# A change to a kernel

A Trainium2 kernel in raw Bass. Each change is traced through the code before it is run; then its result is given, and at the end why.

## The inputs

From the reference program:

~~~python
kernel_name = 'mk_adaln_d2_jaxref_r8_93f8ba'
~~~

The reference program's inputs, by name, type and shape:

~~~text
L0_attn_x: float32 [8, 512, 128]
L0_attn_Wq: float32 [128, 128]
L0_attn_bq: float32 [128]
L0_attn_Wk: float32 [128, 8]
L0_attn_bk: float32 [8]
L0_attn_Wv: float32 [128, 8]
L0_attn_bv: float32 [8]
L0_attn_Wo: float32 [128, 128]
L0_attn_bo: float32 [128]
L0_ffn_wg: float32 [128, 8]
L0_ffn_w1: float32 [8, 128, 512]
L0_ffn_b1: float32 [8, 512]
L0_ffn_w2: float32 [8, 512, 128]
L0_ffn_b2: float32 [8, 128]
L0_c: float32 [8, 128]
L0_wmod: float32 [128, 768]
L1_attn_qkv_w: float32 [384, 128]
L1_attn_temperature: float32 [16, 1, 1]
L1_attn_proj_w: float32 [128, 128]
L1_attn_proj_b: float32 [128]
L1_ffn_wqkv: float32 [2, 128, 1536]
L1_ffn_q_scale: float32 [2, 64]
L1_ffn_k_scale: float32 [2, 64]
L1_ffn_wo: float32 [2, 512, 128]
L1_ffn_ln_g: float32 [2, 128]
L1_ffn_ln_b: float32 [2, 128]
L1_ffn_w1: float32 [2, 128, 682]
L1_ffn_b1: float32 [2, 682]
L1_ffn_w2: float32 [2, 341, 128]
L1_ffn_b2: float32 [2, 128]
L1_c: float32 [8, 128]
L1_wmod: float32 [128, 768]
~~~

## The kernel

This version passes the check below. Parts that the changes do not touch are left out, as marked.

~~~python
import math
from contextlib import ExitStack, contextmanager
import numpy as np
import concourse.bass as bass
from concourse import mybir
F32 = mybir.dt.float32
BF16 = mybir.dt.bfloat16
I32 = mybir.dt.int32
ALU = mybir.AluOpType
ACT = mybir.ActivationFunctionType
AX = mybir.AxisListType
P = 128
B, N, C = 8, 512, 128
NT = B * N
H, D = 16, 8
# ... lines 16 to 24 left out
E, F = 8, 512
CAP = NT * 5 // 4 // E
PAIRS, HD = 4, 64
# ... lines 28 to 34 left out
class Program:
    def __init__(self, nc, ctx, ins):
        self.nc, self.ctx, self.ins, self.sems = nc, ctx, ins, {}
# ... lines 38 to 40 left out
    def sb(self, name, shape, dt=F32):
        self.count += 1
        return self.held[-1].enter_context(self.nc.sbuf_tensor(f"{name}_sb{self.count}", shape, dt))
# ... lines 44 to 49 left out
    def sem(self, name):
        if name not in self.sems:
            self.sems[name] = self.ctx.enter_context(self.nc.semaphore(name))
        return self.sems[name]
    def dram(self, name, shape, dt=F32):
        return self.nc.dram_tensor(name, shape, dt, kind="Internal").ap()
def setup(g):
    nc, ins = g.nc, g.ins
    g.pair = [g.ctx.enter_context(nc.psum_tensor(f"banks{i}", [P, 2, 512], F32)) for i in range(4)]
    g.bank = [g.pair[i // 2][:, i % 2, :] for i in range(8)]
    g.ident = g.sb("ident", [P, P])
# ... lines 61 to 69 left out
    ld, prod = g.sem("setup_loaded"), g.sem("mod_products")
    v, ex = g.sem("setup_vector"), g.sem("exp_of_c")
    with nc.Block() as block:
        @block.sync
        def _(sp):
            for dst, src in ((g.ident[:, :], ins["ident"]), (g.mean_w[:, :], ins["mean_w"]),
                             (g.maskf[:, :, :], ins["masks"]),
                             (cT[:, :, :], ins["cT"]), (wmod[:, :, :], ins["wmod"])):
                sp.dma_start(dst, src).then_inc(ld, 16)
        @block.scalar
        def _(act):
            act.wait_ge(ld, 80)
            act.activation(sil[:, :, :], cT[:, :, :], ACT.Exp, scale=-1.0).then_inc(ex, 1)
        @block.tensor
        def _(pe):
            pe.wait_ge(ld, 80)
            pe.wait_ge(v, 5)
            for layer in range(2):
                for j in range(6):
                    at = 16 * j + 8 * layer
                    mm = pe.matmul(g.bank[0][:, at:at + B], wmod[:, layer, j * C:(j + 1) * C],
                                   sil[:, layer, :], start=(layer + j == 0), stop=True, skip_group_check=True)
            mm.then_inc(prod, 1)
# ... lines 93 to 118 left out
def setup_projection(g):
# ... lines 120 to 147 left out
    g.ns = {n: g.sem("n_" + n) for n in (
        "x_loaded0", "x_loaded1", "mean", "xc", "sq", "var", "veps", "rstd", "spread", "rstd_psum", "xh", "h")}
    g.ps = {n: g.sem("p_" + n) for n in (
# ... lines 151 to 155 left out
        def _(sp):
            for dst, src in ((g.wq[:, :, :, :], g.ins["wqkv"]), (g.pcol[:, 0:5], g.ins["pcol"]),
                             (g.rope[:, :, :], g.ins["rope"]), (g.bv[:, :], g.ins["bv"])):
                sp.dma_start(dst, src).then_inc(s["setup"], 16)
        @block.gpsimd
        def _(pool):
            pool.memset(g.ones_w[:, :], 1.0)
            pool.memset(g.minus_half[:, :], -0.5).then_inc(s["part3"], 2)
            pool.memset(g.vpad[:, :, :, :], 0.0).then_inc(s["v_padded"], 1)
            pool.wait_ge(s["v_padded"], 1)
            pool.memset(g.vpad[:, :, :, D:2 * D], 1.0)
        @block.vector
        def _(dve):
            dve.wait_ge(s["setup"], 64)
            dve.reciprocal(g.pcol[:, 5:6], g.pcol[:, 4:5]).then_inc(s["setup_dve"], 1)
            dve.wait_ge(s["setup_dve"], 1)
            dve.tensor_scalar(g.pcol[:, 5:6], g.pcol[:, 5:6], 1.0 / D, None, ALU.mult)
# ... lines 173 to 201 left out
        mm = pe.matmul(g.bank[1][:, c:c + 1], g.sq[:, c * P:(c + 1) * P], g.mean_w[:, 0:1],
                       start=True, stop=True, skip_group_check=True)
    mm.then_inc(s["var"], 1)
def norm_epsilon(g, dve, m):
# ... lines 206 to 208 left out
    dve.tensor_scalar(g.nvar[:, :], g.bank[1][:, 0:CH], LN_EPS, None, ALU.add).then_inc(s["veps"], 1)
# ... lines 210 to 224 left out
        mm = pe.matmul(g.bank[1][:, c * P:(c + 1) * P], g.nspread[:, c, :], g.ident[:, :],
                       start=True, stop=True, skip_group_check=True)
    mm.then_inc(s["rstd_psum"], 1)
def norm_finish(g, dve, m, slot, scale, shift, col, readers):
# ... lines 229 to 233 left out
    for sem, value in readers:
        dve.wait_ge(sem, value)
# ... lines 236 to 238 left out
def project(g, layer, x):
# ... lines 240 to 244 left out
    with nc.Block() as block:
        @block.sync
        def _(sp):
            def batch(it, slot, last):
                if not isinstance(it, int):
                    sp.wait_ge(g.ns["xc"], it + (base + 1))
                    norm_load(g, sp, it + (base + 2), slot, x[it + (2 - lo)])
                sp.wait_ge(s["v_stored"], it * 17 + 1)
                sp.dma_start(g.v_dram[it].rearrange("c p m -> p c m"),
                             g.vpad[:, :, :, :].rearrange("p c h w -> p c (h w)")).then_inc(s["v_stored"], 16)
                for w in range(2):
                    sp.wait_ge(s["part3"], it * 2 + w + 3)
                    for part in range(PARTS):
                        sp.dma_start(g.qk_dram[it, w, :, part].rearrange("u d h n -> u (d h) n"),
                                     g.parts[:, w, part, :]).then_inc(s["parts_stored"], 16)
            for slot in range(2):
                norm_load(g, sp, lo + base + slot, slot, x[slot])
            paired(sp, lo, hi, batch)
            sp.wait_ge(s["parts_stored"], hi * 2 * PARTS * 16)
            sp.wait_ge(s["v_stored"], hi * 17)
# ... lines 265 to 380 left out
        def _(dve):
            def rotate(it, w, slot):
                dve.wait_ge(s["qk_psum"], it * 4 + 2 * w + 1)
                dve.wait_ge(s["rot"], it * 2)
                dve.scalar_tensor_tensor(out=g.ra[:, w, :], in0=g.bank[2 + 2 * w][:, :],
                                         scalar=g.pcol[:, 2 * w:2 * w + 1], in1=g.rope[:, 0, :],
                                         op0=ALU.add, op1=ALU.mult).then_inc(s["ra"], 1)
                dve.wait_ge(s["qk_psum"], it * 4 + 2 * w + 2)
                dve.scalar_tensor_tensor(out=g.rb[:, w, :], in0=g.bank[3 + 2 * w][:, :],
                                         scalar=g.pcol[:, 2 * w + 1:2 * w + 2], in1=g.rope[:, 1, :],
                                         op0=ALU.add, op1=ALU.mult).then_inc(s["rb"], 1)
# ... lines 392 to 394 left out
                dve.tensor_tensor(g.qk[:, 2 * slot + w, :], g.ra[:, w, :], g.rb[:, w, :], ALU.add).then_inc(s["rot"], 1)
# ... lines 396 to 461 left out
def setup_attention(g):
# ... lines 463 to 483 left out
    g.as_ = {n: g.sem("a_" + n) for n in (
# ... lines 485 to 487 left out
    g.loaded = [g.sem(f"a_loaded{i}") for i in range(UNITS)]
    g.attention_setups += 1
    n_setup = g.attention_setups
    with nc.Block() as block:
        @block.sync
        def _(sp):
            sp.dma_start(g.wo[:, :, :], g.ins["wo"]).then_inc(g.as_["setup"], 16)
            sp.dma_start(g.bo[:, :], g.ins["bo"]).then_inc(g.as_["setup"], 16)
            sp.wait_ge(g.as_["setup"], 32 * n_setup)
        @block.gpsimd
        def _(pool):
            pool.memset(g.K[64:RM, :, :, :], 1.0).then_inc(g.as_["ones_set"], 1)
            pool.wait_ge(g.as_["ones_set"], n_setup)
            pool.memset(g.zero[:, :], 0.0).then_inc(g.as_["zero_set"], 1)
            pool.wait_ge(g.as_["zero_set"], n_setup)
def attend(g, layer, x, x_out):
# ... lines 504 to 522 left out
    with nc.Block() as block:
        @block.sync
        def _(sp):
            def load(i, u, wait_pv=None):
# ... lines 527 to 560 left out
            def batch(i, first, last):
                for q in range(UNITS):
# ... lines 563 to 568 left out
                    if not (first and q == 0):
                        keep(i, q - 1)
                    u = m_unit(q, first, last)
                    if u is not None:
                        move_max(i, u)
                    if q == 0 and not first:
                        pack(i)
                    if q == 3:
                        if not first:
                            store(i)
                        sp.dma_start(g.xres[:, :], x[i - lo]).then_inc(s["x_loaded"], 16)
            for u in range(3):
                load(lo, u)
# ... lines 582 to 589 left out
        def _(pe):
# ... lines 591 to 616 left out
            def b_tile(i, q, k, h):
# ... lines 618 to 624 left out
                elif ring == 0 and (not isinstance(i, int) or i):
# ... lines 626 to 646 left out
            def batch(i, first, last):
                for q in range(UNITS):
                    u, m = a_unit(q, last), m_unit(q, first, last)
                    for k in range(CH):
                        for h in range(UH):
# ... lines 652 to 658 left out
                            elif h == 3 and not (first and q == 0):
                                pv(i, q - 1, CH - 1)
                            if (q, k, h) == (2, 0, 2) and not first:
# ... lines 662 to 671 left out
        def _(act):
            def exp(i, q, k, h):
# ... lines 674 to 676 left out
                if h == 0 and (q or not isinstance(i, int) or i):
# ... lines 678 to 689 left out
            def batch(i, first, last):
                for q in range(UNITS):
                    m = m_unit(q, first, last)
                    for k in range(CH):
                        for h in range(UH):
                            exp(i, q, k, h)
                            if (k, h) == (1, 1) and not (first and q == 0):
# ... lines 697 to 704 left out
        def _(pool):
            def split_max(i, u):
# ... lines 707 to 710 left out
                pool.tensor_tensor(g.mcols[:, :, 0, :], m, g.zero[:, 0:per].rearrange("p (k h) -> p k h", h=UH),
                                   ALU.add).then_inc(s["mpart1"], 1)
# ... lines 713 to 715 left out
                pool.tensor_tensor(g.mcols[:, :, 1, :], g.mres[:, :, :],
                                   g.zero[:, 0:per].rearrange("p (k h) -> p k h", h=UH), ALU.add).then_inc(s["mpart2"], 1)
# ... lines 718 to 720 left out
            def mask_future(i, q, k):
# ... lines 722 to 725 left out
                pool.tensor_tensor(g.seen[:, 0:1], g.zero[:, 0:1], g.zero[:, 0:1], ALU.add)
# ... lines 727 to 733 left out
            def residual(i):
# ... lines 735 to 737 left out
                pool.tensor_tensor(g.xnew[:, :], g.ytmp[:, :], g.xres[:, :], ALU.add).then_inc(s["xnew"], 1)
            def batch(i, first, last):
                for q in range(UNITS):
                    m = m_unit(q, first, last)
                    if m is not None:
                        split_max(i, m)
                    for k in range(CH):
                        if (q, k) == (1, 3) and not first:
# ... lines 746 to 748 left out
                        if (q, k) == (2, 2) and not first:
# ... lines 750 to 756 left out
        def _(dve):
# ... lines 758 to 771 left out
            def output(i):
                gate = g.mod[:, 2, bass.ds(i - 1, 1)] if not isinstance(i, int) else g.mod[:, 2, i - 1:i]
                dve.wait_ge(s["yacc"], i)
                dve.wait_ge(s["xnew"], i - 1)
                dve.tensor_scalar(g.ytmp[:, :], MB[:, :], g.bo[:, layer:layer + 1], gate, ALU.add, ALU.mult)\
                   .then_inc(s["ytmp"], 1)
            def batch(i, first, last):
                for q in range(UNITS):
                    u = a_unit(q, last)
                    for k in range(CH):
                        for h in range(UH):
                            if u is not None:
                                maxima(i, u, k, h)
                            if (q, k, h) == (2, 0, 3) and not first:
                                output(i)
                            if q == 1 and k < 2 and h % 2 == 1 and not first:
# ... lines 788 to 796 left out
def setup_experts(g):
    nc = g.nc
    g.wg = g.sb("wg", [P, E])
    g.route_c = g.sb("route_c", [P, P + 3 * E])
    g.htok = g.sb("htok", [P, NT // P, C])
    g.logits = g.sb("logits", [P, NT // P, E])
# ... lines 803 to 805 left out
    g.gs = {n: g.sem("g_" + n) for n in (
        "setup", "x_loaded", "sq", "turned", "htok", "lpsum", "logits",
        "vec", "counts", "zeros", "zeroed", "scattered", "picked", "pturned", "pscaled", "x2", "x2_stored")}
    s = g.gs
    with nc.Block() as block:
        @block.gpsimd
        def _(pool):
            pool.memset(g.htok[:, :, :], 0.0).then_inc(s["zeros"], 1)
        @block.sync
        def _(sp):
            sp.wait_ge(s["zeros"], 1)
            rows = g.slots.rearrange("(p r) c -> p r c", p=P)
            n = NT // P
            sp.dma_start(rows[:, 0:n, :], g.htok[:, :, :]).then_inc(s["zeroed"], 16)
            sp.dma_start(rows[:, n:, :], g.htok[:, 0:E * CAP // P - n, :]).then_inc(s["zeroed"], 16)
            sp.wait_ge(s["zeroed"], 32)
def gate(g, x):
    nc, s = g.nc, g.gs
    base = B
    with nc.Block() as block:
        @block.sync
        def _(sp):
            def batch(it, slot, last):
                if not isinstance(it, int):
                    sp.wait_ge(g.ns["xc"], it + (base + 1))
                    norm_load(g, sp, it + (base + 2), slot, x[it + 2])
            sp.dma_start(g.wg[:, :], g.ins["wg"]).then_inc(s["setup"], 16)
            sp.dma_start(g.route_c[:, :], g.ins["route_c"]).then_inc(s["setup"], 16)
            for slot in range(2):
                norm_load(g, sp, base + slot, slot, x[slot])
            paired(sp, 0, B, batch)
        @block.tensor
        def _(pe):
            def batch(it, slot, last):
# ... lines 840 to 846 left out
                for c in range(CH):
                    mm = pe.transpose(g.bank[2][:, c * P:(c + 1) * P], g.h[:, c * P:(c + 1) * P], g.ident[:, :])
                mm.then_inc(s["turned"], 1)
                pe.wait_ge(s["logits"], it)
                for c in range(CH):
                    mm = pe.matmul(g.bank[3][:, c * E:(c + 1) * E], g.h[:, c * P:(c + 1) * P], g.wg[:, :],
# ... lines 853 to 859 left out
        def _(act):
            def batch(it, slot, last):
                if not last:
                    norm_square(g, act, it + (base + 1), slot ^ 1)
            norm_square(g, act, base, 0)
            paired(act, 0, B, batch)
        @block.gpsimd
        def _(pool):
            def batch(it, slot, last):
                norm_power(g, pool, it + base)
            paired(pool, 0, B, batch)
        @block.vector
        def _(dve):
            def chunks(tile, it):
                return tile[:, it * CH:(it + 1) * CH, :] if isinstance(it, int) else tile[:, bass.ds(it * CH, CH), :]
            def batch(it, slot, last):
                norm_repeat(g, dve, it + base)
                if not last:
                    norm_center(g, dve, it + (base + 1), slot ^ 1)
                norm_finish(g, dve, it + base, slot, 4, 3, it, [(s["lpsum"], it)])
                if not last:
                    norm_epsilon(g, dve, it + (base + 1))
                dve.wait_ge(s["turned"], it + 1)
                dve.tensor_scalar(chunks(g.htok, it), g.bank[2][:, :].rearrange("p (c n) -> p c n", c=CH),
                                  1.0, None, ALU.mult).then_inc(s["htok"], 1)
                dve.wait_ge(s["lpsum"], it + 1)
                dve.tensor_scalar(chunks(g.logits, it), g.bank[3][:, 0:CH * E].rearrange("p (c n) -> p c n", c=CH),
                                  1.0, None, ALU.mult).then_inc(s["logits"], 1)
            norm_center(g, dve, base, 0)
            norm_epsilon(g, dve, base)
            paired(dve, 0, B, batch)
def route(g):
    nc, s = g.nc, g.gs
    T = NT // P
    big = g.xc[:, 0:T * E].rearrange("p (t e) -> p t e", e=E)
    ex = g.sq[:, 0:T * E].rearrange("p (t e) -> p t e", e=E)
    hot = g.std[:, 0:T * E].rearrange("p (t e) -> p t e", e=E)
    cum = g.xh[:, 0:T * E].rearrange("p (t e) -> p t e", e=E)
    r = g.rstd[:, 0:10 * T].rearrange("p (n t) -> p n t", n=10)
    top, den, pick, pos, keep, slot = (r[:, n, :] for n in range(6))
    tri, rev = g.route_c[:, 0:P], g.route_c[:, P:P + E]
    base, ones = g.route_c[:, P + E:P + 2 * E], g.ones_w[:, 0:T]
    def wide(col):
        return col.unsqueeze(2).broadcast_to([P, T, E])
    def rows(c):
        return c.unsqueeze(1).broadcast_to([P, T, E])
    with nc.Block() as block:
        @block.vector
        def _(dve):
# ... lines 909 to 926 left out
            step(dve.tensor_copy(big, g.bank[5][:, 0:T * E].rearrange("p (t e) -> p t e", e=E)))
            for e in range(E):
                scan = dve.tensor_tensor_scan(ex[:, :, e], ones, big[:, :, e], 0.0, ALU.mult, ALU.add)
                step(scan)
            step(dve.tensor_tensor(ex, ex, big, ALU.subtract))
            step(dve.tensor_tensor(cum, ex, g.bank[4][:, 0:T * E].rearrange("p (t e) -> p t e", e=E), ALU.add))
            step(dve.tensor_tensor(big, cum, hot, ALU.mult))
            step(dve.reduce_sum(pos, big, AX.X))
            step(dve.tensor_scalar(keep, pos, float(CAP), None, ALU.is_le))
# ... lines 936 to 938 left out
            step(dve.scalar_tensor_tensor(out=slot, in0=slot, scalar=-1.0, in1=pos, op0=ALU.add, op1=ALU.add))
            step(dve.tensor_tensor(slot, slot, keep, ALU.mult))
            step(dve.tensor_copy(g.slot_out[:, :], slot))
            step(dve.tensor_scalar(keep, keep, -float(E * CAP), float(E * CAP), ALU.mult, ALU.add))
            step(dve.tensor_tensor(slot, slot, keep, ALU.add))
            step(dve.tensor_copy(g.slot_in[:, :], slot))
            g.route_steps = n
        @block.scalar
        def _(act):
            act.wait_ge(s["vec"], 2)
            act.activation(ex, big, ACT.Exp).then_inc(s["sq"], 1)
        @block.tensor
        def _(pe):
            pe.wait_ge(s["vec"], 10)
            flat = g.std[:, 0:T * E]
            pe.matmul(g.bank[4][:, 0:T * E], tri, flat, start=True, stop=True)
            pe.matmul(g.bank[5][:, 0:T * E], g.ones_w[:, :], flat, start=True, stop=True).then_inc(s["counts"], 1)
    with nc.Block() as block:
        @block.gpsimd
        def _(pool):
            for t in range(T):
                pool.indirect_dma_start(g.slots, bass.IndirectOffsetOnAxis(ap=g.slot_in[:, t:t + 1], axis=0),
# ... lines 961 to 1058 stand in the diff
    with nc.Block() as block:
        @block.gpsimd
        def _(pool):
            for it in range(B):
                if it >= 2:
                    pool.wait_ge(s["picked"], it - 1)
                for t in range(it * CH, (it + 1) * CH):
                    pool.indirect_dma_start(g.htok[:, t, :], None, g.answers,
                                            bass.IndirectOffsetOnAxis(ap=g.slot_out[:, t:t + 1], axis=0))\
                        .then_inc(gathered[it % 2], 16)
        @block.sync
        def _(sp):
            def batch(it, slot, last):
                sp.wait_ge(s["x2"], it)
                sp.dma_start(g.x_in[:, :], x1[it]).then_inc(s["x_loaded"], 16)
                sp.wait_ge(s["x2"], it + 1)
                sp.dma_start(x2[it], g.xh[:, :]).then_inc(s["x2_stored"], 16)
            paired(sp, 0, B, batch)
            sp.wait_ge(s["x2_stored"], B * 16)
        @block.vector
        def _(dve):
            def batch(it, slot, last):
                at, col = slice(it * CH, (it + 1) * CH), slice(it, it + 1)
                if not isinstance(it, int):
                    at, col = bass.ds(it * CH, CH), bass.ds(it, 1)
                dve.wait_ge(gathered[slot], it * (8 * CH) + 8 * CH * (2 - slot))
                dve.wait_ge(s["pturned"], it)
                dve.tensor_tensor(g.xc[:, :].rearrange("p (c n) -> p c n", c=CH), g.htok[:, at, :],
                                  g.gate_w[:, at].unsqueeze(2).broadcast_to([P, CH, C]), ALU.mult)\
# ... lines 1088 to 1090 left out
                dve.tensor_scalar(g.sq[:, :], g.bank[2][:, :], g.mod[:, 5, col], None, ALU.mult)\
# ... lines 1092 to 1095 left out
                dve.tensor_tensor(g.xh[:, :], g.sq[:, :], g.x_in[:, :], ALU.add).then_inc(s["x2"], 1)
            paired(dve, 0, B, batch)
        @block.tensor
        def _(pe):
            with pe.Fori(0, B) as it:
                pe.wait_ge(s["picked"], it + 1)
                pe.wait_ge(s["pscaled"], it)
                for c in range(CH):
                    mm = pe.transpose(g.bank[2][:, c * P:(c + 1) * P], g.xc[:, c * P:(c + 1) * P], g.ident[:, :])
                mm.then_inc(s["pturned"], 1)
def setup_local(g):
    nc = g.nc
    g.lw = g.sb("lw", [P, 2, 3 * INNER])
    g.lwo = g.sb("lwo", [P, 2, PAIRS, C])
    g.lw1 = g.sb("lw1", [P, 2, 2 * HID])
    g.lw2 = g.sb("lw2", [P, 2, HC, C])
# ... lines 1112 to 1114 left out
    g.turn = g.sb("l_turn", [P, 2, 2, 2, CH, HD])
# ... lines 1116 to 1118 left out
    g.xs = g.sb("l_xs", [P, N])
# ... lines 1120 to 1155 left out
    g.ls = {n: g.sem("l_" + n) for n in (
        "setup", "xr_loaded", "xf_loaded", "proj", "sq", "ss", "clip", "inv", "t1", "t2", "tsum", "kn",
        "qk_turned", "qk", "v_psum", "v", "scores", "max", "nbias", "exp", "rsum", "pnorm",
        "turned", "pt", "pv", "o", "wo", "x1", "s2", "mean", "xc", "sq2", "var", "veps", "rstd", "spread", "rstd_psum",
        "xh", "h", "gate_psum", "gate", "gelu", "value_psum", "hidden", "y2", "x2", "final", "stored")}
    g.v_shifted = [g.sem(f"l_v_shifted{c}") for c in range(CH)]
    g.xs_loaded = [g.sem(f"l_xs_loaded{c}") for c in range(CH)]
    s = g.ls
    with nc.Block() as block:
        @block.sync
        def _(sp):
            for dst, src in ((g.lw[:, :, :], g.ins["lw"]), (g.lwo[:, :, :, :], g.ins["lwo"]),
                             (g.lw1[:, :, :], g.ins["lw1"]), (g.lw2[:, :, :, :], g.ins["lw2"]),
                             (g.lcol[:, :, :], g.ins["lcol"]), (g.xpos[:, :, :, :], g.ins["xpos"]),
                             (g.lqk[:, :, :, :], g.ins["lqk"]), (g.bandf[:, :, :], g.ins["band"])):
                sp.dma_start(dst, src).then_inc(s["setup"], 16)
            sp.wait_ge(s["setup"], 8 * 16)
        @block.vector
        def _(dve):
            dve.memset(g.minus_half[:, :, :], -0.5)
            dve.memset(g.graw[:, :, :], 0.0)
            dve.wait_ge(s["setup"], 8 * 16)
            dve.tensor_copy(g.band[:, :, :, :], g.bandf[:, :, :].unsqueeze(2).broadcast_to([P, 2, PAIRS, P]))
            for layer in range(2):
                for w in range(2):
                    dve.tensor_tensor(
                        g.turn[:, layer, w, :, :, :], g.xpos[:, 2 * w:2 * w + 2, :, :],
                        g.lqk[:, layer, 2 * w:2 * w + 2, :].unsqueeze(2).broadcast_to([P, 2, CH, HD]), ALU.mult)
        @block.gpsimd
        def _(pool):
            pool.memset(g.kr[:, :, 0:W], 0.0)
            pool.memset(g.vs[:, 0, :], 0.0)
            pool.memset(g.xs[:, :], 0.0)
            pool.memset(g.s2[:, :], 0.0)
def local_input(g, x, h_out):
    nc, stored = g.nc, g.sem("h_stored")
    base = 3 * B
    with nc.Block() as block:
        @block.sync
        def _(sp):
            def batch(it, slot, last):
                if not isinstance(it, int):
                    sp.wait_ge(g.ns["xc"], it + (base + 1))
                    norm_load(g, sp, it + (base + 2), slot, x[it + 2])
                sp.wait_ge(g.ns["h"], it + (base + 1))
                sp.dma_start(h_out[it], g.h[:, :]).then_inc(stored, 16)
            for slot in range(2):
                norm_load(g, sp, base + slot, slot, x[slot])
            paired(sp, 0, B, batch)
            sp.wait_ge(stored, B * 16)
        @block.tensor
        def _(pe):
            def batch(it, slot, last):
                if not last:
                    norm_mean(g, pe, it + (base + 1), slot ^ 1)
                norm_spread(g, pe, it + base)
                if not last:
                    norm_variance(g, pe, it + (base + 1))
            norm_mean(g, pe, base, 0)
            norm_variance(g, pe, base)
            paired(pe, 0, B, batch)
        @block.scalar
        def _(act):
            def batch(it, slot, last):
                if not last:
                    norm_square(g, act, it + (base + 1), slot ^ 1)
            norm_square(g, act, base, 0)
            paired(act, 0, B, batch)
        @block.gpsimd
        def _(pool):
            def batch(it, slot, last):
                norm_power(g, pool, it + base)
            paired(pool, 0, B, batch)
        @block.vector
        def _(dve):
            def batch(it, slot, last):
                norm_repeat(g, dve, it + base)
                if not last:
                    norm_center(g, dve, it + (base + 1), slot ^ 1)
                norm_finish(g, dve, it + base, slot, 4, 3, it + B, [(stored, it * 16)])
                if not last:
                    norm_epsilon(g, dve, it + (base + 1))
            norm_center(g, dve, base, 0)
            norm_epsilon(g, dve, base)
            paired(dve, 0, B, batch)
def local_layers(g, x_in, x_mid, x_out, x3):
# ... lines 1242 to 1245 left out
    col = lambda layer, n: g.lcol[:, layer, n:n + 1]
    def after(it, per, n):
        return it * per + n if not isinstance(it, int) else max(it * per + n, 0)
    def passes(engine, batch, drain):
        batch(0, 0, 0, 0, 0, False)
        batch(1, 0, 0, 0, 1, False)
        with engine.Fori(2, B - 1) as it:
# ... lines 1253 to 1256 left out
        with engine.Fori(B + 2, 2 * B - 1) as it:
# ... lines 1258 to 1260 left out
    def layer_of(it, new):
        return (0 if it < B else 1) if isinstance(it, int) else new
    def layer_at(it, a, new):
        return layer_of(it, new) if a < CH else new
    with nc.Block() as block:
        @block.sync
        def _(sp):
            def source(b, layer):
                return x_in[b] if layer == 0 else x_mid[b - B]
            def load_xs(b, c, layer):
                if layer == 1:
                    sp.wait_ge(s["stored"], (b - (B - 1)) * 16)
                x, at = source(b, layer), c * P
                lower = 1 if c == 0 else at
                sp.dma_start(g.xs[0:C // 2, at:at + P], x[0:C // 2, at:at + P]).then_inc(g.xs_loaded[c], 16)
                sp.dma_start(g.xs[C // 2:C, lower:at + P], x[C // 2:C, lower - 1:at + P - 1])\
# ... lines 1277 to 1281 left out
            def store(it, layer):
                if layer == 1:
                    sp.wait_ge(s["final"], it - B)
                    sp.dma_start(x_out[it - (1 + B)], g.xo[:, :]).then_inc(s["stored"], 16)
                else:
                    sp.wait_ge(s["x2"], it)
                    sp.dma_start(x_mid[it - 1], g.xo[:, :]).then_inc(s["stored"], 16)
# ... lines 1289 to 1314 left out
            sp.wait_ge(s["stored"], hi * 16)
        @block.tensor
        def _(pe):
            def project(it, a, layer):
# ... lines 1319 to 1322 left out
                if a > 2 or not isinstance(it, int) or it:
                    pe.wait_ge(s["v"], it * CH + a - 2)
                for w in range(2):
                    mm = pe.matmul(QK[:, w, :], g.xs[:, c * P:(c + 1) * P], g.lw[:, layer, w * INNER:(w + 1) * INNER],
                                   start=True, stop=True)
                mm.then_inc(s["proj"], 1)
            def values(it, a, layer, projected):
# ... lines 1330 to 1332 left out
                pe.matmul(VB[:, :], g.xs[:, c * P:(c + 1) * P], g.lw[:, layer, 2 * INNER:3 * INNER],
                          start=True, stop=True).then_inc(s["v_psum"], 1)
            def turn_item(it, a, w):
# ... lines 1336 to 1342 left out
                for p in range(PAIRS):
                    mm = pe.transpose(XB[:, p * P:(p + 1) * P],
                                      src[:, 2 * p:2 * p + 2, :].rearrange("p h d -> p (h d)"), g.ident[:, :])
# ... lines 1346 to 1361 left out
            def turn(it, t, e):
                pe.wait_ge(s["pnorm"], it * 2 * CH + 2 * t + e + 1)
                pe.wait_ge(s["pt"], it * 2 * CH + 2 * t + e)
                for p in range(PAIRS):
                    mm = pe.transpose(TB[:, p * P:(p + 1) * P], g.pn[:, t % 2, e, p, :], g.ident[:, :])
                mm.then_inc(s["turned"], 1)
# ... lines 1368 to 1398 left out
            def spread(it):
                pe.wait_ge(s["spread"], it)
                for c in range(CH):
                    mm = pe.transpose(YB[:, c * P:(c + 1) * P], g.cspread[:, c, :], g.ident[:, :])
# ... lines 1403 to 1409 left out
            def value(it, j, layer):
                w, at = min(P, HID - j * P), j * P
                pe.wait_ge(s["gate"], it * HC)
                pe.wait_ge(s["hidden"], (it - 1) * HC + j)
                pe.matmul(YB[0:w, :], g.lw1[:, layer, at:at + w], g.lh[:, :], start=True, stop=True)\
                  .then_inc(s["value_psum"], 1)
            def narrow(it, layer):
                pe.wait_ge(s["hidden"], it * HC)
                for j in range(HC):
                    w = min(P, HID - j * P)
                    mm = pe.matmul(YB[:, :], g.lw2[0:w, layer, j, :], g.hm[0:w, j, :], start=(j == 0),
                                   stop=(j == HC - 1), skip_group_check=True)
                mm.then_inc(s["y2"], 1)
            def batch(it, new, old, older, age, last):
                for t in range(CH):
                    earlier = age or t
                    ahead = not last or t < 2
                    if earlier:
                        turn(it, t - 1, 0)
# ... lines 1429 to 1439 left out
                    if earlier:
                        turn(it, t - 1, 1)
                    if not last or t < 3:
                        turn_item(it, t + 1, 0)
                    if t == 0 and age > 1:
                        narrow(it - 1, older)
# ... lines 1446 to 1462 left out
            def drain(it, old):
                turn(it, -1, 0)
                turn(it, -1, 1)
                narrow(it - 1, old)
# ... lines 1467 to 1475 left out
                narrow(it, old)
# ... lines 1477 to 1482 left out
        def _(act):
# ... lines 1484 to 1494 left out
            def exps(it, t, e):
                act.wait_ge(s["nbias"], it * CH + t + 1)
                act.wait_ge(s["pnorm"], after(it, 2 * CH, 2 * t + e - 3))
                for p in range(PAIRS):
                    head = 2 * p + e
                    last = act.activation(g.pe_[:, t % 2, e, p, :], SB[:, e, p * P:(p + 1) * P], ACT.Exp,
                                          bias=g.lnb[:, t % 2, e, p:p + 1], scale=g.linv[:, t, 0, head:head + 1],
                                          accum_out=g.lsm[:, t % 2, e, p:p + 1])
                last.then_inc(s["exp"], 1)
            def copy_pt(it, t, e):
                act.wait_ge(s["turned"], it * 2 * CH + 2 * t + e + 1)
# ... lines 1506 to 1518 left out
            def gelu(it):
                act.wait_ge(s["gate"], it * HC)
                act.wait_ge(s["hidden"], (it - 1) * HC)
# ... lines 1522 to 1555 left out
        def _(pool):
            def add_turned(it, a):
# ... lines 1558 to 1562 left out
                pool.tensor_tensor(g.lts[:, :, :, :], g.lt1[:, :, :, :], g.lt2[:, :, :, :], ALU.add)\
# ... lines 1564 to 1570 left out
            def normalise(it, t, e):
# ... lines 1572 to 1574 left out
                pool.wait_ge(s["turned"], after(it, 2 * CH, m - 3))
# ... lines 1576 to 1600 left out
        def _(dve):
            def table(a, layer, k, d, n):
                return g.turn[:, layer, :, k, a % CH, d].unsqueeze(2).broadcast_to([P, 2, NH, n])
# ... lines 1604 to 1652 left out
            def residual(it):
# ... lines 1654 to 1657 left out
                dve.tensor_tensor(g.s2[0:C // 2, :], g.xr[0:C // 2, :], YB[0:C // 2, :], ALU.add)\
                   .then_inc(s["s2"], 1)
                dve.tensor_tensor(g.s2[C // 2:C, 1:N], g.xr[C // 2:C, 0:N - 1], YB[C // 2:C, 0:N - 1], ALU.add)\
                   .then_inc(s["s2"], 1)
                dve.tensor_tensor(g.x1l[:, :], g.xr[:, :], YB[:, :], ALU.add).then_inc(s["x1"], 1)
# ... lines 1663 to 1666 left out
            def epsilon(it):
                dve.wait_ge(s["var"], it)
                dve.wait_ge(s["rstd"], it - 1)
                dve.tensor_scalar(g.cvar[:, :], YB[:, 0:CH], LN_EPS, None, ALU.add).then_inc(s["veps"], 1)
# ... lines 1671 to 1675 left out
            def finish_norm(it, layer):
# ... lines 1677 to 1681 left out
                dve.tensor_scalar(g.lh[:, :], g.cxh[:, :], col(layer, 0), col(layer, 1), ALU.mult, ALU.add)\
                   .then_inc(s["h"], 1)
            def gate(it, j, layer):
# ... lines 1685 to 1687 left out
                dve.tensor_scalar(g.graw[0:w, j, :], YB[0:w, :], g.lcol[0:w, layer, at:at + 1], None, ALU.add)\
                   .then_inc(s["gate"], 1)
            def hidden(it, j, layer):
# ... lines 1691 to 1694 left out
                dve.scalar_tensor_tensor(out=g.hm[0:w, j, :], in0=YB[0:w, :],
                                         scalar=g.lcol[0:w, layer, 3 + j:4 + j], in1=g.gl[0:w, j, :],
                                         op0=ALU.add, op1=ALU.mult).then_inc(s["hidden"], 1)
            def output(it, layer):
                x2 = g.xo if layer == 0 else g.x2l
                dve.wait_ge(s["y2"], it)
                dve.wait_ge(s["stored"], (it - 1) * 16)
                dve.scalar_tensor_tensor(out=x2[:, :], in0=YB[:, :], scalar=col(layer, 2), in1=g.x1l[:, :],
                                         op0=ALU.add, op1=ALU.add).then_inc(s["x2"], 1)
                if layer == 1:
                    at = it - 1
                    scale = g.mod[:, 5, bass.ds(at, 1)] if not isinstance(at, int) else g.mod[:, 5, at:at + 1]
                    dve.wait_ge(s["x2"], it)
                    dve.wait_ge(s["xf_loaded"], (it - B) * 16)
                    dve.scalar_tensor_tensor(out=g.xo[:, :], in0=x2[:, :], scalar=scale, in1=g.xf[:, :],
                                             op0=ALU.mult, op1=ALU.add).then_inc(s["final"], 1)
            def batch(it, new, old, older, age, last):
                for t in range(CH):
# ... lines 1713 to 1715 left out
                    if t == 0 and age > 1:
                        hidden(it - 1, 2, older)
# ... lines 1718 to 1722 left out
                    if t == 3 and age:
                        hidden(it, 0, old)
# ... lines 1725 to 1730 left out
                    if t == 3 and age:
                        hidden(it, 1, old)
# ... lines 1733 to 1749 left out
            def drain(it, old):
                hidden(it - 1, 2, old)
# ... lines 1752 to 1759 left out
                for j in range(HC):
                    hidden(it, j, old)
# ... lines 1762 to 1766 left out
            rotate(0, 1, 0)
            over_norm(0, 0)
            passes(dve, batch, drain)
def build(nc, ins, out):
    with ExitStack() as ctx:
        g = Program(nc, ctx, ins)
        g.qk_dram = g.dram("qk_dram", [2 * B, 2, UNITS, PARTS, D, UH, N], BF16)
        g.v_dram = g.dram("v_dram", [2 * B, CH, P, H * VW])
        g.o_dram = g.dram("o_dram", [2 * B * UNITS, P, N])
        x1, x2, x3, hx, hy = (g.dram(n, [B, P, N]) for n in ("x1", "x2", "x3", "hx", "hy"))
        g.slots = g.dram("slots", [E * CAP, C])
        g.answers = g.dram("answers", [E * CAP, C])
        g.slots_by_expert = g.slots.rearrange("(e s p) c -> e p s c", e=E, p=P)
        g.answers_by_expert = g.answers.rearrange("(e s p) c -> e p s c", e=E, p=P)
        setup(g)
        with g.memory():
            setup_projection(g)
            with g.memory():
                setup_attention(g)
                project(g, 0, ins["xT"])
                attend(g, 0, ins["xT"], x1)
# ... lines 1788 to 1795 stand in the diff
                setup_attention(g)
                project(g, 1, x2)
                attend(g, 1, x2, x3)
            local_input(g, x3, hx)
        with g.memory():
            setup_local(g)
            local_layers(g, hx, hy, out, x3)
def heads_to_partitions(w):
    lead = w.shape[:-1]
    return np.ascontiguousarray(
        np.moveaxis(w.reshape(*lead, UNITS, UH, D), -1, -2).reshape(*lead, C))
def constants():
    i = np.arange(P)
    later = (i[None, :] > i[:, None])
    masks = np.stack([np.where(later, NEG, 0.0), np.where(later.T, NEG, 0.0)], 1).astype(np.float32)
    pos = np.arange(N, dtype=np.float32)
    freqs = (1.0 / np.float32(10000.0) ** (np.arange(0, D, 2, dtype=np.float32) / np.float32(D))).astype(np.float32)
    ang = (pos[:, None] * freqs[None, :]).astype(np.float32)
    cos, sin = np.cos(ang).T, np.sin(ang).T
    c8, s8 = np.concatenate([cos, -cos]), np.concatenate([sin, sin])
    rope = np.stack([heads_to_partitions(np.tile(t, (H, 1)).T).T for t in (c8, s8)], 1).astype(np.float32)
    tri = (i[:, None] <= i[None, :]).astype(np.float32)
    e = np.arange(E, dtype=np.float32)
    route_c = np.concatenate([tri, np.tile(np.concatenate([E - e, e * CAP, np.ones(E)]), (P, 1))], 1)
    half = np.arange(0, HD, 2, dtype=np.float32)
    f = 1.0 / np.float32(10000.0) ** (half / np.float32(HD))
# ... lines 1822 to 1824 left out
    xs = ((half + np.float32(0.4 * HD)) / np.float32(1.4 * HD))[None, :] ** power[:, None]
    xs = np.concatenate([xs, xs], -1)
    sign = np.concatenate([-np.ones(HD // 2), np.ones(HD // 2)])
    xs_q = xs * QK_SCALE
    tables = [np.cos(ang) * xs_q, np.sin(ang) * sign * xs_q, np.cos(ang) / xs, np.sin(ang) * sign / xs]
# ... lines 1830 to 1834 left out
    return {"route_c": route_c.astype(np.float32), "xpos": np.ascontiguousarray(xpos),
            "band": band.astype(np.float32),
            "ident": np.eye(P, dtype=np.float32), "mean_w": np.full((P, P), 1.0 / C, np.float32),
            "masks": masks, "rope": np.ascontiguousarray(rope)}
def layouts(a):
    h2p = heads_to_partitions
    turn = np.r_[D // 2:D, 0:D // 2]
    def turned(w):
        return w.reshape(*w.shape[:-1], H, D)[..., turn].reshape(w.shape)
# ... lines 1844 to 1847 left out
    zero = np.zeros((C, C), np.float32)
    w1 = a["L1_attn_qkv_w"].T
    wqkv = np.stack([
        np.stack([h2p(wq), h2p(turned(wq)), h2p(wk), h2p(turned(wk)), wv, zero], 1),
        np.stack([h2p(w1[:, 0:C]), h2p(w1[:, C:2 * C]), w1[:, 2 * C:3 * C], zero, zero, zero], 1)], 1)
    temp = np.repeat(a["L1_attn_temperature"].reshape(H), D)
    pcol = np.stack([h2p(bq), h2p(turned(bq)), h2p(bk), h2p(turned(bk)), h2p(temp)], 1)
# ... lines 1855 to 1866 left out
    lw2 = np.zeros((P, 2, HC, C), np.float32)
# ... lines 1868 to 1870 left out
    return {
        "wg": a["L0_ffn_wg"], "ew1": a["L0_ffn_w1"],
        "ew2": a["L0_ffn_w2"].reshape(E, F // P, P, C).transpose(0, 2, 1, 3),
        "eb1": a["L0_ffn_b1"].reshape(E, F // P, P).transpose(0, 2, 1),
        "eb2": np.repeat(a["L0_ffn_b2"][:, None, :], P, 1),
        "lw": a["L1_ffn_wqkv"].transpose(1, 0, 2),
        "lqk": np.tile(np.stack([qs, qs[:, turn_l], ks, ks[:, turn_l]], 1), (P, 1, 1, 1)),
        "lwo": a["L1_ffn_wo"].reshape(2, PAIRS, P, C).transpose(2, 0, 1, 3),
        "lw1": a["L1_ffn_w1"].transpose(1, 0, 2), "lw2": lw2, "lcol": lcol,
        "xT": a["L0_attn_x"].transpose(0, 2, 1),
# ... lines 1881 to 1886 left out
def kernel(**inputs):
# ... lines 1888 to 1892 left out
    ins = {k[3:]: nc.dram_tensor(k, v.shape, mybir.dt.from_np(v.dtype), kind="ExternalInput").ap()
           for k, v in arrays.items()}
    out = nc.dram_tensor("out_0", (B, C, N), F32, kind="ExternalOutput").ap()
    build(nc, ins, out)
    r = run_bass_kernel_spmd(nc, [arrays], core_ids=[0])
    return np.ascontiguousarray(r.results[0]["out_0"].transpose(0, 2, 1))
~~~

## The check

Each version is built for the chip and then run in the instruction-level simulator with its race detector on. The run must end, and the outputs must be finite and agree with the reference within bounds. A version can fail by a data race, a semaphore race, a deadlock, NaN or inf, wrong values, a read of memory that it has not written, or a refusal by the build. The simulator fills memory that was never written with NaN and refuses most reads of bytes that still belong to an earlier tile. The race detector takes semaphore waits and drains, with what follows from them, as order. Queue order serves between TensorE's matmuls and transposes, except in the row-tile case below; on another engine it does not order a compute instruction's write after an earlier compute instruction's read, whatever the distance. It also counts as data races, when nothing orders them, two engines on one PSUM bank and 32-partition quadrant, reads included; two matmuls from different row tiles of one tiling mode into one bank and quadrant; and two Pool instructions in which different Q7 cores both read or both write the same 16 partitions, the cores being counted from each operand's start partition. A wait on an engine's compute instruction covers its earlier compute instructions. Most reads of SBUF or PSUM bytes last written under another tensor's name are refused, padding included.

## Change 1, to the kernel above

~~~diff
--- before.py
+++ after.py
@@ -961,98 +961,134 @@
                                         g.htok[:, t, :], None, bounds_check=E * CAP - 1, oob_is_err=False)\
                     .then_inc(s["scattered"], 16)
             pool.wait_ge(s["scattered"], 16 * T)
+        @block.sync
+        def _(sp):
+            for e in range(2):
+                load_weights(g, sp, e, e)
 def setup_expert_loop(g):
     g.ew1 = g.sb("ew1", [P, 2, F])
     g.ew2 = g.sb("ew2", [P, 2, F])
     g.eb1 = g.sb("eb1", [P, 2, F // P])
     g.eb2 = g.sb("eb2", [P, 2, C])
-    g.eh = g.sb("eh", [P, F // P, CAP])
-    g.exT = g.sb("exT", [P, CAP])
+    g.eh = g.sb("eh", [P, 2, F // P, CAP])
+    g.exT = g.sb("exT", [P, 2, CAP])
     g.es = {n: g.sem("e_" + n) for n in ("turned", "xT", "hidden", "relu", "answer", "biased", "stored")}
     g.eload = [g.sem(f"e_loaded{i}") for i in range(2)]
+    g.ewload = [g.sem(f"e_weights{i}") for i in range(2)]
+def load_weights(g, sp, e, par):
+    sp.dma_start(g.ew1[:, par, :], g.ins["ew1"][e]).then_inc(g.ewload[par], 16)
+    sp.dma_start(g.ew2[:, par, :].rearrange("p (f c) -> p f c", c=C), g.ins["ew2"][e]).then_inc(g.ewload[par], 16)
+    sp.dma_start(g.eb1[:, par, :], g.ins["eb1"][e]).then_inc(g.ewload[par], 16)
+    sp.dma_start(g.eb2[:, par, :], g.ins["eb2"][e]).then_inc(g.ewload[par], 16)
 def experts(g):
     nc, s = g.nc, g.es
-    ST = CAP // P
+    ST, FT = CAP // P, F // P
     HALF = CAP // 2
     xs = [g.qk[:, :, :], g.ra[:, :, :]]
     ys = [g.rb[:, :, :], g.res[:, :, :]]
     def tile(t):
         return t.rearrange("p a n -> p (a n)")[:, 0:CAP].rearrange("p (s c) -> p s c", c=C)
+    def pairs(engine, two):
+        two(0, True, False)
+        with engine.Fori(1, E // 2 - 1) as i:
+            two(i, False, False)
+        two(E // 2 - 1, False, True)
     with nc.Block() as block:
         @block.sync
         def _(sp):
-            def load(e, par):
-                sp.dma_start(g.ew1[:, par, :], g.ins["ew1"][e]).then_inc(g.eload[par], 16)
-                sp.dma_start(g.ew2[:, par, :].rearrange("p (f c) -> p f c", c=C), g.ins["ew2"][e])\
-                  .then_inc(g.eload[par], 16)
-                sp.dma_start(g.eb1[:, par, :], g.ins["eb1"][e]).then_inc(g.eload[par], 16)
-                sp.dma_start(g.eb2[:, par, :], g.ins["eb2"][e]).then_inc(g.eload[par], 16)
+            def load_slots(e, par):
                 sp.dma_start(tile(xs[par]), g.slots_by_expert[e]).then_inc(g.eload[par], 16)
-            def two(i, last):
+            def two(i, first, last):
                 for par in range(2):
-                    if par == 0:
-                        sp.wait_ge(s["answer"], i * 2 * ST)
-                        load(i * 2 + 1, 1)
-                    sp.wait_ge(s["biased"], (i * 2 + par + 1) * ST)
-                    sp.dma_start(g.answers_by_expert[i * 2 + par], tile(ys[par])).then_inc(s["stored"], 16)
-                    if par == 0 and not last:
-                        load(i * 2 + 2, 0)
-            load(0, 0)
-            with sp.Fori(0, E // 2 - 1) as i:
-                two(i, False)
-            two(E // 2 - 1, True)
+                    e = i * 2 + par
+                    if not (last and par):
+                        if not (first and par == 0):
+                            sp.wait_ge(s["answer"], e * ST)
+                            load_weights(g, sp, e + 1, par ^ 1)
+                            load_slots(e + 1, par ^ 1)
+                    sp.wait_ge(s["biased"], (e + 1) * ST)
+                    sp.dma_start(g.answers_by_expert[e], tile(ys[par])).then_inc(s["stored"], 16)
+            for e in range(2):
+                load_slots(e, e)
+            pairs(sp, two)
             sp.wait_ge(s["stored"], 16 * E)
         @block.tensor
         def _(pe):
-            with pe.Fori(0, E // 2) as i:
+            def turn(e, par, nth):
+                pe.wait_ge(g.eload[par], nth * 16 + 16)
+                pe.wait_ge(s["xT"], e * 2)
+                for t in range(ST):
+                    bank, col = (g.bank[0], t * P) if t < 4 else (g.bank[1], 0)
+                    mm = pe.transpose(bank[:, col:col + P], tile(xs[par])[:, t, :], g.ident[:, :])
+                mm.then_inc(s["turned"], 1)
+            def widen(e, par, nth):
+                pe.wait_ge(g.ewload[par], nth * 64 + 64)
+                pe.wait_ge(s["xT"], e * 2 + 2)
+                for f in range(FT):
+                    for half in range(2):
+                        n = f * 2 + half
+                        if not (isinstance(e, int) and e * 8 + n < 4):
+                            pe.wait_ge(s["relu"], e * 8 + n - 3)
+                        pe.matmul(g.bank[2 + n % 4][:, 0:HALF], g.ew1[:, par, f * P:(f + 1) * P],
+                                  g.exT[:, par, half * HALF:(half + 1) * HALF], start=True, stop=True)\
+                          .then_inc(s["hidden"], 1)
+            def narrow(e, par):
+                pe.wait_ge(s["relu"], e * 8 + 8)
+                for t in range(ST):
+                    if not (isinstance(e, int) and e * ST + t < 2):
+                        pe.wait_ge(s["biased"], e * ST + t - 1)
+                    bank = g.bank[6 + (par * ST + t) % 2]
+                    for f in range(FT):
+                        mm = pe.matmul(bank[:, 0:C], g.eh[:, par, f, t * P:(t + 1) * P],
+                                       g.ew2[:, par, f * C:(f + 1) * C], start=(f == 0), stop=(f == FT - 1))
+                    mm.then_inc(s["answer"], 1)
+            def two(i, first, last):
                 for par in range(2):
-                    pe.wait_ge(g.eload[par], i * 80 + 80)
-                    pe.wait_ge(s["xT"], (i * 2 + par) * 2)
-                    for t in range(ST):
-                        bank, col = (g.bank[0], t * P) if t < 4 else (g.bank[1], 0)
-                        mm = pe.transpose(bank[:, col:col + P], tile(xs[par])[:, t, :], g.ident[:, :])
-                    mm.then_inc(s["turned"], 1)
-                    pe.wait_ge(s["xT"], (i * 2 + par) * 2 + 2)
-                    for f in range(F // P):
+                    e = i * 2 + par
+                    widen(e, par, i)
+                    if not (last and par):
+                        turn(e + 1, par ^ 1, i + par)
+                    narrow(e, par)
+            turn(0, 0, 0)
+            pairs(pe, two)
+        @block.scalar
+        def _(act):
+            def two(i, first, last):
+                for par in range(2):
+                    e = i * 2 + par
+                    if not first:
+                        act.wait_ge(s["answer"], (e - 1) * ST)
+                    for f in range(FT):
                         for half in range(2):
                             n = f * 2 + half
-                            pe.wait_ge(s["relu"], (i * 2 + par) * 8 + n - 3) if n >= 4 else None
-                            pe.matmul(g.bank[2 + n % 4][:, 0:HALF], g.ew1[:, par, f * P:(f + 1) * P],
-                                      g.exT[:, half * HALF:(half + 1) * HALF], start=True, stop=True)\
-                              .then_inc(s["hidden"], 1)
-                    pe.wait_ge(s["relu"], (i * 2 + par) * 8 + 8)
-                    for t in range(ST):
-                        if t >= 2:
-                            pe.wait_ge(s["biased"], (i * 2 + par) * ST + t - 1)
-                        for f in range(F // P):
-                            mm = pe.matmul(g.bank[6 + t % 2][:, 0:C], g.eh[:, f, t * P:(t + 1) * P],
-                                           g.ew2[:, par, f * C:(f + 1) * C], start=(f == 0), stop=(f == F // P - 1))
-                        mm.then_inc(s["answer"], 1)
-                    pe.wait_ge(s["biased"], (i * 2 + par + 1) * ST)
-        @block.scalar
-        def _(act):
-            with act.Fori(0, E // 2) as i:
-                for par in range(2):
-                    act.wait_ge(s["answer"], (i * 2 + par) * ST)
-                    for f in range(F // P):
-                        for half in range(2):
-                            n = f * 2 + half
-                            act.wait_ge(s["hidden"], (i * 2 + par) * 8 + n + 1)
-                            act.activation(g.eh[:, f, half * HALF:(half + 1) * HALF], g.bank[2 + n % 4][:, 0:HALF],
-                                           ACT.Relu, bias=g.eb1[:, par, f:f + 1]).then_inc(s["relu"], 1)
+                            act.wait_ge(s["hidden"], e * 8 + n + 1)
+                            act.activation(g.eh[:, par, f, half * HALF:(half + 1) * HALF],
+                                           g.bank[2 + n % 4][:, 0:HALF], ACT.Relu, bias=g.eb1[:, par, f:f + 1])\
+                               .then_inc(s["relu"], 1)
+            pairs(act, two)
         @block.vector
         def _(dve):
-            with dve.Fori(0, E // 2) as i:
+            def copy_turned(e, par):
+                dve.wait_ge(s["turned"], e + 1)
+                if not (isinstance(e, int) and e < 2):
+                    dve.wait_ge(s["hidden"], (e - 1) * 8)
+                dve.tensor_copy(g.exT[:, par, 0:512], g.bank[0][:, :]).then_inc(s["xT"], 1)
+                dve.tensor_copy(g.exT[:, par, 512:CAP], g.bank[1][:, 0:CAP - 512]).then_inc(s["xT"], 1)
+            def bias(e, par, t):
+                if t == 0 and not (isinstance(e, int) and e < 2):
+                    dve.wait_ge(s["stored"], (e - 1) * 16)
+                dve.wait_ge(s["answer"], e * ST + t + 1)
+                dve.tensor_tensor(tile(ys[par])[:, t, :], g.bank[6 + (par * ST + t) % 2][:, 0:C], g.eb2[:, par, :],
+                                  ALU.add).then_inc(s["biased"], 1)
+            def two(i, first, last):
                 for par in range(2):
-                    dve.wait_ge(s["turned"], i * 2 + par + 1)
-                    dve.wait_ge(s["hidden"], (i * 2 + par) * 8)
-                    dve.tensor_copy(g.exT[:, 0:512], g.bank[0][:, :]).then_inc(s["xT"], 1)
-                    dve.tensor_copy(g.exT[:, 512:CAP], g.bank[1][:, 0:CAP - 512]).then_inc(s["xT"], 1)
-                    dve.wait_ge(s["stored"], (i * 2 + par) * 16)
+                    e = i * 2 + par
+                    if not (last and par):
+                        copy_turned(e + 1, par ^ 1)
                     for t in range(ST):
-                        dve.wait_ge(s["answer"], (i * 2 + par) * ST + t + 1)
-                        dve.tensor_tensor(tile(ys[par])[:, t, :], g.bank[6 + t % 2][:, 0:C], g.eb2[:, par, :],
-                                          ALU.add).then_inc(s["biased"], 1)
+                        bias(e, par, t)
+            copy_turned(0, 0)
+            pairs(dve, two)
 def combine(g, x1, x2):
     nc, s = g.nc, g.gs
     gathered = [g.sem(f"g_gathered{i}") for i in range(2)]
@@ -1788,8 +1824,8 @@
             with g.memory():
                 setup_experts(g)
                 gate(g, x1)
+                setup_expert_loop(g)
                 route(g)
-                setup_expert_loop(g)
                 experts(g)
                 combine(g, x1, x2)
             with g.memory():
~~~

### Trace

1. Hunks in order.
- `route`, second Block: a sync program now issues `load_weights` for experts 0 and 1 beside the pool scatter. It touches `g.ew1`, `g.ew2`, `g.eb1`, `g.eb2` and the new `g.ewload`.
- `setup_expert_loop`: `g.eh` and `g.exT` gain a parity axis. `ewload` is two new semaphores.
- `experts`, sync: weights and slots are loaded one expert ahead, with loads moved and `eload` now counting 16 per load.
- Tensor: the order becomes widen(e), turn(e+1), narrow(e). Banks are 0-1 for turn, 2-5 for widen, 6-7 by the parity of `par*ST+t`. The closing `biased` wait is gone.
- Scalar: the `answer` wait becomes `(e-1)*ST`.
- Vector: `copy_turned` one expert ahead; the `stored` wait becomes `(e-1)*16`.
- `build`: `setup_expert_loop` moves before `route`.

2. Sizes. CAP = 4096*5/4/8 = 640, ST = 5, FT = 4, HALF = 320. `eh` grows by 4*640*4 = 10240 bytes per partition and `exT` by 2560. The total cannot be formed from the printed lines. A 320-column fp32 output is 1280 bytes, inside one 2 KiB bank.

3. Are the prefetched weights written under their names before any read? `setup_expert_loop(g)` now precedes `route(g)`, so tensors and semaphores exist. widen(0,0,0) waits `ewload[0]` >= 64, which is four DMAs of 16. widen(1,1,0) waits `ewload[1]` >= 64. The scatter touches `htok` and `slots` only. ScalarE's read of `eb1` follows `hidden`, which follows that PE wait. Ordered.

4. Reload of a parity. At e=0 the load is skipped by `first and par == 0`. At e=1, SP waits `answer` >= 5 and loads expert 2 into parity 0. `ew1` and `ew2` were last read by matmuls before answer 5, and `eb1` before relu 8, which narrow(0) awaited. Is `eb2[0]`, read by bias(0,4) after answer 5, free? SP already passed `sp.wait_ge(s["biased"], (e + 1) * ST)` = 5 in its e=0 step. At e=6 it waits answer 30 and biased 30 has passed; e=7 loads nothing.

5. Load counts. turn(e+1, par^1, i+par): e=0 gives turn(1,1,0), `eload[1]` >= 16; e=1 gives turn(2,0,1), `eload[0]` >= 32; e=2 gives turn(3,1,1), 32; e=6 gives turn(7,1,3), 64. Each parity has one load outstanding at a time, since the next is issued after an answer that follows the previous wait. `ewload` for e=2 is 128, likewise alone. These semaphores are split by parity, so no mixing.

6. PSUM. Turn(1) waits xT >= 2, the two copies of expert 0 out of banks 0-1. Widen e=1, n=0 waits relu 8+0-3 = 5, the read of expert 0's n=4 in bank 2. Narrow e=1, t=0 uses bank 6+5%2 = 7 and waits biased 4, the release of expert 0's t=3 in bank 7. e=2, t=0 uses bank 6 and waits biased 9, which is expert 1's t=3, bank 6+8%2 = 6. Banks are released before reuse.

7. SBUF reuse. `exT[0]` for e=2 waits `hidden` >= 8, all of widen(0). `eh[0]` for e=2 waits `answer` >= 5, all of narrow(0); e=7 waits 30, narrow(5). Both closed.

8. Does the pipeline stall? PE in order: widen(1), turn(2), narrow(1). turn(2) needs slots 2, which SP issues at e=1 after answer 5 and biased 5, both from expert 0. DVE does copy_turned(2) before bias(1), and narrow(1) t=2 needs biased 6, which DVE reaches once turn(2) is done. turn(3) needs answer 10 and biased 10, from expert 1. No cycle.

9. The output tile `ys[par]`. DVE waits `dve.wait_ge(s["stored"], (e - 1) * 16)` before bias(e,0). For e=2 this is `stored` >= 16, meant to show that store 0, which read `ys[0]` (`g.rb`), is done. Which increments can reach `stored`? SP issues store 0 after biased 5 and store 1 after biased 10, both `.then_inc(s["stored"], 16)` on the same semaphore. SP has no `stored` wait between them; the only one is `16 * E` at the end.

10. Is store 1 kept back until DVE's wait for 16 has passed? It needs biased 10, from bias(1,4). bias(1,0) has no `stored` wait, since e=1 is under 2. Further, DVE runs copy_turned(3) before bias(2,0). That needs turned 4, hence turn(3), hence slots 3, which SP issues after store 1. So store 1 is always issued before the wait for 16 is met, and store 0 is known finished by nothing.

11. Can order on the SP queue save it? The Trainium skill's DMA page says that completion is not FIFO per issuing engine, and that two DMAs in flight sharing one semaphore let an intermediate threshold pass with the earlier transfer not fully landed. Increments of store 1 can therefore make up the 16. The same holds in the middle: e=4 waits 48 with stores 0 to 3 issued. The old line waited `(i * 2 + par) * 16`, the total of every store so far, so no later store could contribute.

12. The consequence underneath is that bias(2,0) writes `g.rb` while store 0 may still read it. The same missing order would show as a data race; the first thing at fault is the wait itself, which two different increments can meet.

13. Remaining place: the final `stored` wait of 128 counts all eight stores, and `combine` reads `answers` in a later Block. That is sound.

14. Weighing. Loads, banks, `eh` and `exT` are ordered by printed waits. The `stored` wait of `(e - 1) * 16` leaves stores e-2 and e-1 both outstanding on one semaphore, starting with expert 2 and on every schedule. A semaphore race is forecast, with the data race on `ys` as the second possible form. A pass would need the detector to take SP's two stores as finishing in order.

Verdict before the run: it fails with a semaphore race (chance of passing: 9 in 100).

### Result

The version passed the check. It also gave the right result on a Trainium2 chip.

## Why change 1 passed

A near version failed with a data race:

~~~text
PsumBankConflict: PSUM bank conflict (core 0): PE WRITE(banks3) and the earlier DVE READ(banks3) both use PSUM bank 6, partitions 0-31, and nothing orders them: the earlier instruction is DVE instruction #830 and engine PE is only synchronized with DVE instructions through #829.
Prior Instruction I-5875 : DVE TensorTensor wait:S[e_answer]>=35 out=[dt.float32@rb_sb30_set+512:[[1024, 128], [1, 128]]] in=[dt.float32@banks3_set:[[1024, 128], [1, 128]], dt.float32@eb2_sb68_set:[[256, 128], [1, 128]]] op=AluOpType.add  update:S[e_biased]++1
[cut]
~~~

From that version to this one:

~~~diff
--- before.py
+++ after.py
@@ -1004,5 +1004,4 @@
                     if not (last and par):
                         if not (first and par == 0):
-                            sp.wait_ge(s["turned"], e)
                             sp.wait_ge(s["answer"], e * ST)
                             load_weights(g, sp, e + 1, par ^ 1)
@@ -1039,5 +1038,5 @@
                     if not (isinstance(e, int) and e * ST + t < 2):
                         pe.wait_ge(s["biased"], e * ST + t - 1)
-                    bank = g.bank[6 + t % 2]
+                    bank = g.bank[6 + (par * ST + t) % 2]
                     for f in range(FT):
                         mm = pe.matmul(bank[:, 0:C], g.eh[:, par, f, t * P:(t + 1) * P],
@@ -1080,5 +1079,5 @@
                     dve.wait_ge(s["stored"], (e - 1) * 16)
                 dve.wait_ge(s["answer"], e * ST + t + 1)
-                dve.tensor_tensor(tile(ys[par])[:, t, :], g.bank[6 + t % 2][:, 0:C], g.eb2[:, par, :],
+                dve.tensor_tensor(tile(ys[par])[:, t, :], g.bank[6 + (par * ST + t) % 2][:, 0:C], g.eb2[:, par, :],
                                   ALU.add).then_inc(s["biased"], 1)
             def two(i, first, last):
~~~

The tightest place is the bank reuse between experts, since PE's closing wait for each expert on all `biased` increments is gone. `pe.wait_ge(s["biased"], e * ST + t - 1)` covers everything but the latest bias, so consecutive answers must alternate banks. `g.bank[6 + (par * ST + t) % 2]` ensures this: expert 6, t=4 uses bank 6; expert 7, t=0 uses bank 7, and its wait of 34 releases bank 7.

The near version used `6 + t % 2`, giving bank 6 for both. The message fits: `e_answer>=35` and offset 512 mark expert 6, t=4, the 35th bias, while PE is ordered only through #829. Experts 1 to 6 escaped likely because `turn(e + 1, ...)` waits for slots issued after `biased` reached e*5; `not (last and par)` skips that for expert 7.

The `stored` wait is sound too. Before `bias(e,0)` for e=2 to 6, `copy_turned(e+1)` needs that slot load, queued by SP after stores 0 to e-1; for e=7, the load of slots 7 follows stores 0 to 5. These DMAs span 128 partitions, hence 16 engines. The Trainium skill's DMA page says a semaphore increment lands only after every earlier write of its engine, so the needed stores have landed already. That rule comes from the skill page; that the checker reasons so is likely, not shown.

The trace in hindsight. The forecast was wrong. Step 11 went wrong: "Increments of store 1 can therefore make up the 16." It applied the shared-semaphore warning to `dve.wait_ge(s["stored"], (e - 1) * 16)` alone, without asking what DVE had already waited for.

Step 10 held the answer: turn(3) needs slots 3, issued after store 1. PE waits for `eload[1]` to reach its full 32, and that load uses the same 16 engines as the stores. By the same page's strongly ordered increment, stores 0 and 1 are then finished and `stored` stands at 32 before the wait for 16. Completion is not FIFO in general, but a full count from a later 16-engine DMA on the same rings does cover the earlier writes.

Step 10's own closing clause, "store 0 is known finished by nothing", was therefore false, and so was step 14's claim that two stores stay outstanding "on every schedule". Step 12's data race on `g.rb` falls with it; the passing version does not have it. Step 3 left out `g.slot_in`, which the scatter also reads; the weight loads do not touch it, so nothing follows from that. Step 6 did close the bank risk correctly, but did not check the hand-over from expert 6 to 7, the only one without a turn in between.

To carry over. When a semaphore threshold seems open to a later DMA's increments, check whether the waiter already depends on the full count of a still later DMA on the same rings of the same 16 engines. When an end-of-iteration wait is replaced by a lagged one, check that buffers alternate across the iteration boundary, with an odd count and in the last trip.
